# A change to a kernel

A Trainium2 kernel in raw Bass. Each change is traced through the code before it is run; then its result is given, and at the end why.

## The inputs

The reference program's inputs, by name, type and shape:

~~~text
x: float32 [6250, 128]
src: int32 [100000]
dst: int32 [100000]
edge_attr_64: float32 [100000, 64]
edge_type_64: int32 [100000]
edge_weight: float32 [100000]
node_vec: float32 [6250]
L0_gnn_W_node: float32 [128, 128]
L0_gnn_b_node: float32 [128]
L0_gnn_W_edge: float32 [64, 128]
L0_gnn_b_edge: float32 [128]
L0_gnn_lyr_We: float32 [2, 128, 128]
L0_gnn_lyr_be: float32 [2, 128]
L0_gnn_lyr_W: float32 [2, 128, 128]
L0_gnn_att_src: float32 [2, 128]
L0_gnn_att_dst: float32 [2, 128]
L0_gnn_lyr_bias: float32 [2, 128]
L1_gnn_W: float32 [128, 128]
L1_gnn_b: float32 [128]
L2_gnn_rel_table: float32 [64, 128]
L2_gnn_Wq: float32 [128, 128]
L2_gnn_bq: float32 [128]
L2_gnn_Wk: float32 [128, 128]
L2_gnn_bk: float32 [128]
L2_gnn_Wv: float32 [128, 128]
L2_gnn_bv: float32 [128]
L2_gnn_W1: float32 [257, 128]
L2_gnn_b1: float32 [128]
L2_gnn_W2: float32 [128, 1]
L2_gnn_b2: float32 [1]
L2_gnn_time_coeff: float32 []
L3_gnn_W_in: float32 [128, 128]
L3_gnn_b_in: float32 [128]
L3_gnn_W_msg: float32 [128, 128]
L3_gnn_W_ih: float32 [384, 128]
L3_gnn_b_ih: float32 [384]
L3_gnn_W_hh: float32 [384, 128]
L3_gnn_b_hh: float32 [384]
L3_gnn_W_out: float32 [128, 128]
L3_gnn_b_out: float32 [128]
~~~

## The kernel

This version passes the check below. Parts that the changes do not touch are left out, as marked.

~~~python
from contextlib import ExitStack, contextmanager
import numpy as np
import concourse.bass as bass
from concourse import mybir
F32 = mybir.dt.float32
I32 = mybir.dt.int32
BF16 = mybir.dt.bfloat16
ALU = mybir.AluOpType
ACT = mybir.ActivationFunctionType
AX = mybir.AxisListType.X
P = 128
N = 6250
E = 100000
D = 128
BLOCKS = -(-N // P)
QUADS = -(-BLOCKS // 4)
NBP = QUADS * 4
NPAD = NBP * P
GT = 4
GE = GT * P
GROUPS = -(-E // GE)
# ... lines 22 to 31 left out
RING = 4
# ... lines 33 to 35 left out
WCOLS = D + 3
# ... lines 37 to 42 left out
HEADS = 8
HD = D // HEADS
# ... lines 45 to 48 left out
VT = TILES + BLOCKS - 1
ITERS = VT // GT
# ... lines 51 to 57 left out
        self.sem, self.n = sem, 0
# ... lines 59 to 62 left out
def build(nc, A, out):
    top = ExitStack()
    with top:
        def sb(stack, name, shape, dt=F32):
            return stack.enter_context(nc.sbuf_tensor(name, shape, dt))
# ... lines 68 to 70 left out
        def sem(stack, name):
            s = stack.enter_context(nc.semaphore(name))
            used.append(s)
            return s
# ... lines 75 to 85 left out
        iota = sb(top, "iota", [P, P])
        x_n = sb(top, "x_n", [P, NBP * D])
# ... lines 88 to 98 left out
        drel_v = sb(top, "drel_v", [P, VT])
# ... lines 100 to 146 left out
        b_v = load("bv", [P, D], rep(A["L2_gnn_bv"]))
# ... lines 148 to 192 left out
        has_in = sb(top, "has_edges", [P, NBP])
        bkp = sb(top, "bkp", [P, GT * D], BF16)
        ones3 = sb(top, "ones3", [P, P], BF16)
        before = sb(top, "vt_before", [TP, TC], I32)
# ... lines 197 to 227 left out
        with phase() as st:
# ... lines 229 to 253 left out
            mult = sb(st, "mult", [P, GROUPS // SLOTS])
# ... lines 255 to 275 left out
            with nc.Block() as block:
# ... lines 277 to 312 left out
                def _(act):
# ... lines 314 to 320 left out
                    with nc.allow_non_contiguous_dma(reason="one edge of each chunk, small bias columns"):
# ... lines 322 to 324 left out
                        act.dma_start(nv[:, 0:BLOCKS - 1], A["node_vec"][0:(BLOCKS - 1) * P].rearrange("(b p) -> p b", p=P)).then_inc(s_wld, 16)
                        act.dma_start(nv[0:N - (BLOCKS - 1) * P, BLOCKS - 1:BLOCKS],
                                      col(A["node_vec"][(BLOCKS - 1) * P:N])).then_inc(s_wld, 16)
                @block.gpsimd
                def _(pool):
                    g = nc.gpsimd
                    g.iota(giota[:, :], pattern=[[HALF_G, 2]], base=0, channel_multiplier=1).then_inc(s_cp, 1)
                    g.iota(viota[:, :], pattern=[[P, VC]], base=0, channel_multiplier=1).then_inc(s_cp, 1)
                    g.iota(iota_i[:, :], pattern=[[1, P]], base=0, channel_multiplier=0).then_inc(s_cp, 1)
# ... lines 334 to 467 left out
        with phase() as st:
# ... lines 469 to 535 left out
            with nc.Block() as block:
                @block.sync
                def _(sp):
                    sp.dma_start(row(dflat_v[0:1]), pad_i[0:1, 0:1]).then_inc(s_rst, 16)
                    sp.dma_start(row(dflat_v[VT * P + 1:VT * P + 2]), pad_i[0:1, 1:2]).then_inc(s_rst, 16)
                    def bring_x():
                        sp.dma_start(x_n[:, 0:(BLOCKS - 1) * D].rearrange("p (b d) -> p b d", d=D),
                                     A["x"][0:(BLOCKS - 1) * P, :].rearrange("(b p) d -> p b d", p=P)).then_inc(s_x, 16)
                        sp.dma_start(x_n[0:N - (BLOCKS - 1) * P, (BLOCKS - 1) * D:BLOCKS * D],
                                     A["x"][(BLOCKS - 1) * P:N, :]).then_inc(s_x, 16)
# ... lines 546 to 548 left out
                    for i in range(3):
                        sp.dma_start(bkp[i:i + 1, :].rearrange("o (t d) -> o t d", d=D), bk_piece[0:1, i, :].unsqueeze(1).to_broadcast([1, GT, D])).then_inc(s_bkp, 16)
# ... lines 551 to 559 left out
                def _(pool):
                    g = nc.gpsimd
                    g.iota(tcol_i[:, :], pattern=[[1, TC]], base=0, channel_multiplier=TC).then_inc(s_io, 1)
                    g.iota(viota_i, pattern=[[1, VT]], base=0, channel_multiplier=0).then_inc(s_io, 1)
                    g.iota(vch_i[:, :], pattern=[[VR, RC]], base=0, channel_multiplier=1).then_inc(s_io, 1)
                    g.iota(pid_i[:, :], pattern=[[0, 2]], base=0, channel_multiplier=1).then_inc(s_io, 1)
                    keep_gathers(pool, A["x"], KEPT_FIRST, KEPT_PREP - KEPT_FIRST, k_land, k_st)
                @block.tensor
                def _(pe):
# ... lines 569 to 587 left out
                    mm(ps_t[(NT + 1) % 2][:, 0:2], b_node[:, 0:1].to_broadcast([P, P]), att_w[:, 0, :], start=True, stop=True).then_inc(s_wt, 1)
# ... lines 589 to 595 left out
                    mm(ps_t[(NT + 1) % 2][:, 0:D + 2], b_col[:, 0:1].to_broadcast([P, P]), w_gat1[:, :], start=True, stop=True).then_inc(s_wt, 1)
# ... lines 597 to 601 left out
                    mm(ps_t[NT % 2][:, 0:D], b_in[:, 0:1].to_broadcast([P, P]), w_msg[:, :], start=True, stop=True).then_inc(s_wt, 1)
# ... lines 603 to 875 left out
        def landed(name, slots=SLOTS):
            return [top.enter_context(nc.semaphore(f"{name}_landed{k}")) for k in range(slots)]
# ... lines 878 to 886 left out
        def gat_logits(l):
            with phase() as st:
                part = sb(st, f"g{l}_parts", [P, 2, 3, NBP], BF16)
                rest = sb(st, f"g{l}_rest", [P, 2, NBP])
                trow = sb(st, f"g{l}_lo_rows", [P, RING, 2 * GE], BF16)
                oh = sb(st, f"g{l}_oh", [P, RING, 2 * GE], BF16)
# ... lines 893 to 901 left out
                s_part = sem(st, f"g{l}_parts_ready")
# ... lines 903 to 917 left out
                with nc.Block() as block:
                    @block.gpsimd
                    def _(pool):
                        nc.gpsimd.iota(pid_i[:, :], pattern=[[0, 1]], base=0, channel_multiplier=1).then_inc(s_pid, 1)
# ... lines 922 to 926 left out
                    def _(act):
                        act.wait_ge(s_pid, 2)
                        nc.scalar.activation(neg_pid[:, :], pid[:, :], ACT.Copy, scale=-1.0).then_inc(s_pid, 1)
                        act.wait_ge(s_pid, 3)
                        act.sem_inc(s_oh2, RING)
                        def digits(g, k):
                            act.dma_start(trow[:, k % RING, :], lo_rows[bass.ds(g, 1), :].to_broadcast([P, 2 * GE])).then_inc(s_lo[k % RING], 16)
                        def onehot(i, k, more):
# ... lines 935 to 939 left out
                            nc.scalar.activation(oh[:, k, GE:2 * GE], sq[:, k % 2, :], ACT.Relu, scale=-1.0, bias=1.0).then_inc(s_oh2, 1)
# ... lines 941 to 943 left out
                        rounds = GROUPS // RING
# ... lines 945 to 955 left out
                    def _(dve):
                        v = nc.vector
                        def onehot(g, k, r):
                            dve.wait_ge(s_lo[k % RING], r * 16 + 16)
                            dve.wait_ge(s_c, g + 1)
                            v.tensor_scalar(oh[:, k % RING, 0:GE], trow[:, k % RING, 0:GE], pid[:, :], None, ALU.is_equal).then_inc(s_oh, 1)
                        def match(g, k):
                            hi = hi_g[:, :, bass.ds(g * GT, GT)].unsqueeze(3).to_broadcast([P, 2, GT, NBP])
                            dve.wait_ge(s_pick, g + 1)
                            v.tensor_tensor(eq[:, k % 2, :, :, :], iota[:, 0:NBP].unsqueeze(1).unsqueeze(1).to_broadcast([P, 2, GT, NBP]), hi,
                                            ALU.is_equal).then_inc(s_eq, 1)
# ... lines 967 to 974 left out
                        def add(g, k):
                            dve.wait_ge(s_pick, g + 3)
                            v.tensor_tensor(u[:, bass.ds(g * GT, GT)], pick[:, k % 2, 0, :], pick[:, k % 2, 1, :], ALU.add).then_inc(s_u, 1)
# ... lines 978 to 992 left out
                        for a, tab in enumerate(tabs):
                            left = tab[:, :]
                            for i in range(3):
                                v.tensor_copy(part[:, a, i, :], left).then_inc(s_part, 1)
                                n += 1
                                dve.wait_ge(s_part, n)
                                if i < 2:
                                    v.tensor_tensor(rest[:, a, :], left, part[:, a, i, :], ALU.subtract).then_inc(s_part, 1)
                                    n += 1
                                    dve.wait_ge(s_part, n)
# ... lines 1003 to 1021 left out
                    def _(pe):
                        pe.sem_inc(s_c, RING)
                        pe.wait_ge(s_part, 10)
# ... lines 1025 to 1036 left out
        def segment_softmax(name, x, heads, last_max=None, aside=None, kept=None):
            tiles, flat = TILES, dst_flat
            CH = 112
            J = tiles // CH
            R = heads * CH
            W = J * P
            with phase() as st:
# ... lines 1044 to 1067 left out
                s_o = sem(st, name + "_max_back")
# ... lines 1069 to 1074 left out
                with nc.Block() as block:
                    @block.sync
                    def _(sp):
                        def load(t, o):
                            for h in range(heads):
                                sp.dma_start(t[h * CH:(h + 1) * CH, :],
                                             flat[o:o + tiles * P].rearrange("(c i) -> c i", c=CH)).then_inc(s_d, 16)
                                with nc.allow_non_contiguous_dma(reason="one edge of each chunk"):
                                    sp.dma_start(next_dst[h * CH:(h + 1) * CH, 1 - o:2 - o],
                                                 flat[o + W:o + CH * W + 1:W].rearrange("(c i) -> c i", i=1)).then_inc(s_d, 16)
# ... lines 1085 to 1099 left out
                    def _(pe):
# ... lines 1101 to 1114 left out
                        for n, (j, m) in enumerate(parts if last_max is None else parts + parts):
# ... lines 1116 to 1122 left out
                            t.then_inc(s_o, 1)
                    @block.scalar
                    def _(act):
# ... lines 1126 to 1128 left out
                        for n, (j, m) in enumerate(parts):
                            act.wait_ge(s_o, n + 1)
# ... lines 1131 to 1133 left out
                    def _(dve):
# ... lines 1135 to 1142 left out
                        def scan(out, way, init):
                            def rev(ap):
                                return ap[:, ::-1] if way else ap
                            return v.tensor_tensor_scan(rev(out), rev(new[:, way:W + way]), rev(xs), init, ALU.add, ALU.max)
                        for way in range(2):
                            if way == 0:
                                dve.wait_ge(s_d, 4 * 16 * heads)
                                v.tensor_tensor(new[:, 0:W], da, db, ALU.not_equal)
                                link(v.tensor_tensor(new[:, W:W + 1], next_dst[:, 0:1], next_dst[:, 1:2], ALU.not_equal))
                                link(v.tensor_scalar(new, new, -BIG, None, ALU.mult))
                            cut = new[:, way:W + way]
# ... lines 1154 to 1156 left out
                            end = 0 if way else W - 1
# ... lines 1158 to 1179 left out
                        if last_max is not None:
                            v.scalar_tensor_tensor(bw, new[:, 1:W + 1], 0.0, fw, ALU.is_lt, ALU.mult)
                        v.tensor_tensor(xs, xs, fw, ALU.subtract).then_inc(s_m, 1)
                        if last_max is not None:
                            lj = last_max.rearrange("p (c j) -> p c j", j=J)
                            for n, (j, m) in enumerate(parts):
                                dve.wait_ge(s_o, len(parts) + n + 1)
                                v.tensor_copy(lj[:, :, j:j + m], ps_x[(len(parts) + n) % 2][:, 0:m * R].rearrange("p (j r) -> p r j", r=R)).then_inc(s_lc, 1)
                            dve.wait_ge(s_lc, len(parts))
        def rel_softmax():
            CH = P // HEADS
            J = VT // CH
            W = J * P
            LOW = -BIG
            parts = [(j, min(4, J - j)) for j in range(0, J, 4)]
            with phase() as st:
                xs = tmp[:, 0:W]
                cut = acc[:, :].bitcast(BF16)[:, 0:W + 1]
                junk = acc[:, :].bitcast(BF16)[:, W + 2:2 * W + 1]
                one = sb(st, "rel_sm_one", [P, W])[:, :]
                two = score[:, :, :].rearrange("p h t -> p (h t)")
                ends = sb(st, "rel_sm_ends", [P, 4])
                inner = sb(st, "rel_sm_inner", [P, 1])
                rows_ = sb(st, "rel_sm_rows", [1, 4, P])
                first = sb(st, "rel_sm_first", [1, 2, P])
                give = sb(st, "rel_sm_give", [1, 2, P])
                start = sb(st, "rel_sm_start", [P, 2])
# ... lines 1207 to 1212 stand in the diff
                s_xc = sem(st, "rel_sm_turned_copied")
                s_t = sem(st, "rel_sm_ends_ready")
                s_e = sem(st, "rel_sm_ends_turned")
                s_g = sem(st, "rel_sm_given")
                s_s = sem(st, "rel_sm_starts")
                s_m = sem(st, "rel_sm_shifted")
                s_o = sem(st, "rel_sm_turned_back")
                s_oc = sem(st, "rel_sm_exps")
                s_c = sem(st, "rel_sm_chain")
                xj = score[:, :, :].rearrange("p h (c j) -> p (h c) j", j=J)
                with nc.Block() as block:
                    @block.sync
                    def _(sp):
                        with nc.allow_non_contiguous_dma(reason="one edge of each chunk"):
                            for h in range(HEADS):
                                sp.dma_start(cut[h * CH:(h + 1) * CH, W:W + 1], cut_v[W:CH * W + 1:W].rearrange("(c i) -> c i", i=1)).then_inc(s_cut, 16)
                        for h in range(HEADS // 2, HEADS):
# ... lines 1230 to 1236 stand in the diff
                            if n >= 2:
                                pe.wait_ge(s_xc, n - 1)
                            for i in range(m):
                                t = nc.tensor.transpose(ps_x[n % 2][:, i * P:(i + 1) * P], xj[:, :, j + i], ident[:, :])
                            t.then_inc(s_x, 1)
                        pe.wait_ge(s_t, 1)
                        for i in range(4):
                            t = nc.tensor.matmul(ps_e[:, i, :], ends[:, i:i + 1], ident[:, :], start=True, stop=True)
                        t.then_inc(s_e, 1)
# ... lines 1246 to 1249 left out
                        for n, (j, m) in enumerate(parts):
# ... lines 1251 to 1253 left out
                            for i in range(m):
                                t = nc.tensor.transpose(ps_x[n % 2][:, i * P:(i + 1) * P], xs[:, (j + i) * P:(j + i + 1) * P], ident[:, :])
                            t.then_inc(s_o, 1)
                    @block.scalar
                    def _(act):
                        for h in range(HEADS // 2):
                            act.dma_start(cut[h * CH:(h + 1) * CH, 0:W], cut_v[0:CH * W].rearrange("(c i) -> c i", c=CH)).then_inc(s_cut, 16)
                        for n, (j, m) in enumerate(parts):
                            act.wait_ge(s_x, n + 1)
# ... lines 1263 to 1268 stand in the diff
                        act.wait_ge(s_oc, len(parts))
                    @block.vector
                    def _(dve):
                        v = nc.vector
                        c = Count(s_c)
                        def link(ins):
                            dve.wait_ge(s_c, c.inc(ins))
                        def scan(out, x, way, init):
                            def rev(ap):
                                return ap[:, ::-1] if way else ap
                            return v.tensor_tensor_scan(rev(out), rev(cut[:, way:W + way]), rev(x), init, ALU.add, ALU.max)
# ... lines 1280 to 1284 left out
                        dve.wait_ge(s_cut, 16 * 2 * HEADS)
# ... lines 1286 to 1292 left out
                        v.tensor_tensor(ends[:, 3:4], inner[:, :], cut[:, W:W + 1], ALU.min)
                        v.tensor_copy(ends[:, 0:1], one[:, W - 1:W])
# ... lines 1295 to 1311 left out
        def gat_sums(l):
# ... lines 1313 to 1317 left out
            def finish(dve, act, s_ch, s_e):
# ... lines 1319 to 1333 left out
                if l == 0:
                    v.tensor_copy(has_in[:, :], has[:, :])
# ... lines 1336 to 1351 left out
            LOADED = 4
# ... lines 1353 to 1356 left out
            with phase() as st:
                vr = sb(st, f"e{l}_values", [P, LOADED, GT, D])
                oh = sb(st, f"e{l}_oh", [P, RING, GT, P])
                zero = sb(st, f"e{l}_zero", [P, WCOLS])
                wv = tmp[:, :].rearrange("p (s w) -> p s w", w=WCOLS)
                wv4 = wv.rearrange("p (g t) w -> p g t w", t=GT)
                ps_b = ps(st, f"e{l}_psb", [P, BANKS, 512])
                k_land, k_st = keep_sems(st, f"e{l}")
                s_val = [sem(st, f"e{l}_val{k}") for k in range(LOADED)]
                s_zero = sem(st, f"e{l}_zero_ready")
                s_wv = sem(st, f"e{l}_weighted_ready")
                s_o = sem(st, f"e{l}_visits_added")
# ... lines 1369 to 1372 left out
                with nc.Block() as block:
                    @block.gpsimd
                    def _(pool):
                        keep_gathers(pool, gat_src(l), first, live, k_land, k_st, s_o, added)
                    @block.sync
                    def _(sp):
                        def bring(g):
                            if g >= LOADED:
                                sp.wait_ge(s_wv, g + 1 - LOADED)
                            if g >= first:
                                sp.wait_ge(k_st[(g - first) % KEEP], ((g - first) // KEEP + 1) * 16)
                            sp.dma_start(vr[:, g % LOADED, :, :], edge_v[g * P:(g + 1) * P, :].rearrange("p (t d) -> p t d", d=D)).then_inc(s_val[g % LOADED], 16)
# ... lines 1385 to 1393 left out
                    def _(dve):
                        v = nc.vector
                        def step(i, k):
                            n = i * WSLOTS + k
                            if n >= RING:
                                dve.wait_ge(s_o, i * (WSLOTS * GT) + (k + 1 - RING) * GT)
                            if n < GROUPS:
                                dve.wait_ge(s_val[k % LOADED], i * (WSLOTS // LOADED * 16) + (k // LOADED + 1) * 16)
                                w = gx[:, :, bass.ds(n * GT, GT)]
                                v.tensor_copy(wv4[:, k, :, D:WCOLS], w.rearrange("p h t -> p t h"))
                                v.tensor_tensor(wv4[:, k, :, 0:D], vr[:, k % LOADED, :, :], w[:, 0, :].unsqueeze(2).to_broadcast([P, GT, D]), ALU.mult)
                            v.tensor_tensor(oh[:, k % RING, :, :], iota[:, :].unsqueeze(1).to_broadcast([P, GT, P]),
                                            drel_v[:, bass.ds(n * GT, GT)].unsqueeze(2).to_broadcast([P, GT, P]), ALU.is_equal).then_inc(s_wv, 1)
# ... lines 1407 to 1416 left out
                        dve.wait_ge(s_tk, BLOCKS)
                        finish(dve, None, s_fin, s_e)
                    @block.tensor
                    def _(pe):
                        for i in range(0, ITERS // RING):
                            for k in range(RING):
# ... lines 1423 to 1428 left out
                                pe.wait_ge(s_wv, n + 1)
                                for t in range(GT):
                                    bank, slot = banks[k % 2 * GT + t], slots[k % 2 * GT + t]
                                    nc.tensor.matmul(ps_b[:, bass.ds(bank, 1), 0:WCOLS].rearrange("p o d -> p (o d)"), oh[:, k, t, :],
                                                     wv[:, bass.ds(slot, 1), :].rearrange("p o d -> p (o d)"),
                                                     start=False, stop=True, skip_group_check=True).then_inc(s_o, 1)
                    @block.scalar
                    def _(act):
# ... lines 1437 to 1440 left out
                        for b in range(BLOCKS):
                            n = act.value_load(ends_row[0:1, b:b + 1], min_val=1, max_val=VT)
                            act.wait_ge(s_o, n)
# ... lines 1444 to 1449 left out
        def add_bias(v, b, q):
            part = blocks3(x_n)[:, q * 4:q * 4 + 4, :]
# ... lines 1452 to 1454 left out
        def norm_nodes(name, gather_in, w, width, stores, take_act, take_dve, begin=None, fetch=None):
            with phase() as st:
# ... lines 1457 to 1489 left out
                with nc.Block() as block:
# ... lines 1491 to 1514 left out
                    def _(act):
# ... lines 1516 to 1518 left out
                        for q in range(QUADS + 3):
                            if q < QUADS:
                                act.wait_ge(s_nm, q + 1)
                                for j in range(4):
                                    b = q * 4 + j
                                    if b < 4 * QUADS:
                                        m = f(junk[:, j, :], blk(x_n, b), ACT.Square, bias=nm[:, b:b + 1], accum_out=var[:, b:b + 1])
                                m.then_inc(s_sq, 1)
                                act.wait_ge(s_sq, q + 1)
                                f(four(sd, q), four(var, q), ACT.Sqrt, bias=eps_c[:, :], scale=1.0 / D).then_inc(s_sd, 1)
# ... lines 1529 to 1536 left out
                    def _(pool):
                        for q in range(QUADS):
                            pool.wait_ge(s_r, 2 * q + 2)
                            for j in range(4):
                                b = q * 4 + j
                                m = nc.gpsimd.tensor_scalar(blk(x_n, b), blk(x_n, b), sd[:, b:b + 1], off[:, b:b + 1], ALU.mult, ALU.add)
                            m.then_inc(s_x, 1)
                    @block.tensor
                    def _(pe):
                        for q in range(QUADS + 1):
                            if q < QUADS:
# ... lines 1548 to 1550 left out
                                for j in range(4):
                                    m = nc.tensor.transpose(ps_a[q % 2][:, j * P:(j + 1) * P], blk(x_n, q * 4 + j), ident[:, :])
# ... lines 1553 to 1574 left out
        def gat_in(dve, v, q, tot, blk, s_in):
            for j in range(4):
                b = q * 4 + j
                v.scalar_tensor_tensor(blk(x_n, b), blk(tmp, b), of_self[:, b:b + 1], blk(x_n, b), ALU.mult, ALU.add).then_inc(s_in, 1)
            dve.wait_ge(s_in, q * 4 + 4)
            for j in range(4):
                b = q * 4 + j
                m = v.scalar_tensor_tensor(blk(x_n, b), blk(acc, b), of_sum[:, b:b + 1], blk(x_n, b), ALU.mult, ALU.add,
                                           accum_out=tot[:, b:b + 1])
            return m
        def gcn_in(dve, v, q, tot, blk, s_in):
            for j in range(4):
                b = q * 4 + j
                m = v.scalar_tensor_tensor(blk(x_n, b), blk(acc, b), dis[:, b:b + 1], blk(x_n, b), ALU.mult, ALU.add,
                                           accum_out=tot[:, b:b + 1])
            return m
        def rel_in(dve, v, q, tot, blk, s_in):
            a4 = acc[:, q * 4 * D:(q + 1) * 4 * D].rearrange("p (b d) -> p b d", d=HD)
            v.tensor_tensor(a4, a4, wide(zrel[:, q * 4 * HEADS:(q + 1) * 4 * HEADS], HD), ALU.mult).then_inc(s_in, 1)
            dve.wait_ge(s_in, q + 1)
            for j in range(4):
                b = q * 4 + j
                m = v.scalar_tensor_tensor(blk(x_n, b), blk(acc, b), 1.0, blk(x_n, b), ALU.mult, ALU.add,
                                           accum_out=tot[:, b:b + 1])
            return m
        def rel_begin(eng, v, s_pre, s_act):
            if v is None:
                return
            v.tensor_scalar(zrel[:, :], zrel[:, :], 1e-30, None, ALU.max).then_inc(s_pre, 1)
            eng.wait_ge(s_pre, 1)
            v.reciprocal(zrel[:, :], zrel[:, :]).then_inc(s_pre, 1)
            eng.wait_ge(s_pre, 2)
        def gcn_take(dve, v, q, ps_c, gsb, s_eva, s_ch):
            return v.tensor_tensor(acc[:, q * 4 * D:(q + 1) * 4 * D].rearrange("p (j d) -> p j d", d=D), ps_c[:, :, 0:D],
# ... lines 1609 to 1626 stand in the diff
                for k in range(2):
                    body(i * 2 + k, k, lambda d: True)
            for q in range(whole * 2, QUADS):
                body(q, q % 2, lambda d: q + d < QUADS)
        def ggn_edges():
            with phase() as st:
                rows = sb(st, f"ggn_rows", [P, SLOTS, GT, D])
                oh = sb(st, f"ggn_oh", [P, 2, GT, P])
                ps_o = [ps(st, f"ggn_pso{i}", [P, 512]) for i in range(2)]
# ... lines 1636 to 1638 left out
                s_o = sem(st, f"ggn_sums_done")
# ... lines 1640 to 1650 left out
                with nc.Block() as block:
                    @block.gpsimd
                    def _(pool):
                        pool.sem_inc(s_o, RING)
                        gather_rows(pool, rows, ggn_tab, s_row, s_o)
# ... lines 1656 to 1659 left out
                    def _(dve):
                        v_ = nc.vector
                        def front(v, k):
                            for t in range(GT):
                                col_ = bass.ds(v * GT + t, 1)
                                i = v_.tensor_scalar(oh[:, k % 2, t, :], iota[:, :], dst_tab[:, col_], None, ALU.is_equal)
                            i.then_inc(s_oh, 1)
                        def back(v, k):
                            b = dve.value_load(blk_row[0:1, bass.ds(v, 1)], min_val=0, max_val=BLOCKS - 1)
                            dve.wait_ge(s_acc, v + 2)
                            dve.wait_ge(s_o, v + 1 + RING)
                            ab = acc[:, bass.ds(b * D, D)]
# ... lines 1672 to 1711 left out
                    def _(pe):
                        for q in range(QUADS + 2):
                            if q < QUADS:
                                if q >= 2:
                                    pe.wait_ge(s_xT, q - 1)
                                for j in range(4):
                                    m = nc.tensor.transpose(ps_a[q % 2][:, j * P:(j + 1) * P], x_n[:, (q * 4 + j) * D:(q * 4 + j + 1) * D], ident[:, :])
# ... lines 1719 to 1731 left out
                        for i in range(0, V // RING):
                            for k in range(RING):
# ... lines 1734 to 1739 left out
                                for t in range(GT):
                                    m = nc.tensor.matmul(ps_o[k % 2][:, 0:D], oh[:, k % 2, t, :], rows[:, bass.ds(slot, 1), t, :].rearrange("p o d -> p (o d)"),
                                                         start=(t == 0), stop=(t == GT - 1))
                                m.then_inc(s_o, 1)
        def gcn_edges():
            with phase() as st:
                rows = sb(st, "gcn_rows", [P, SLOTS, GT, D])
                oh = sb(st, "gcn_oh", [P, 2, GT, P])
# ... lines 1748 to 1766 left out
                s_o = sem(st, "gcn_sums_done")
# ... lines 1768 to 1777 left out
                with nc.Block() as block:
                    @block.gpsimd
                    def _(pool):
                        pool.sem_inc(s_o, RING)
# ... lines 1782 to 1786 left out
                    def _(act):
# ... lines 1788 to 1792 left out
                        def digits(n, k):
                            act.dma_start(dig[:, k, 0:GE], d_rows[bass.ds(n, 1), :].to_broadcast([P, GE])).then_inc(s_dig[k], 16)
                            act.dma_start(dig[:, k, GE:2 * GE], t_rows[bass.ds(n, 1), :].to_broadcast([P, GE])).then_inc(s_dig[k], 16)
                        def static(i, k, more):
                            n = i * RING + k
                            act.wait_ge(s_ohr, n + 1)
                            act.dma_start(oh_dram[bass.ds(n * P, P), :], oh2[:, k, :]).then_inc(s_ost[k], 16)
# ... lines 1800 to 1802 left out
                            f(nvv[:, bass.ds(n * GT, GT), :], ps_n[k % 2], ACT.Copy).then_inc(s_nvc, 1)
# ... lines 1804 to 1816 left out
                        f(tm_v[:, :], tm_v[:, :], ACT.Tanh, scale=half_rtc[:, :]).then_inc(s_th, 1)
# ... lines 1818 to 1820 left out
                    def _(dve):
# ... lines 1822 to 1836 left out
                        def back(n, k):
                            b = dve.value_load(blk_row[0:1, bass.ds(n, 1)], min_val=0, max_val=BLOCKS - 1)
                            dve.wait_ge(s_acc, n + 2)
                            dve.wait_ge(s_o, n + 1 + RING)
# ... lines 1841 to 1845 left out
                        def static(i, k):
# ... lines 1847 to 1852 left out
                            v.tensor_scalar(oh2[:, k, GE:2 * GE], dig[:, k, GE:2 * GE], pid[:, 1:2], None, ALU.is_equal).then_inc(s_ohr, 1)
# ... lines 1854 to 1873 left out
                        v.tensor_tensor(tm_v[:, :].unsqueeze(2), nvv[:, :, 0:1], tm_v[:, :].unsqueeze(2), ALU.subtract).then_inc(s_tm, 1)
# ... lines 1875 to 1882 left out
                    def _(pe):
                        mm = nc.tensor.matmul
                        pe.sem_inc(s_acc, 2)
                        def body(n, k):
# ... lines 1887 to 1894 left out
                            m.then_inc(s_o, 1)
# ... lines 1896 to 1927 left out
        def ggn_gates():
            with phase() as st:
# ... lines 1930 to 1963 left out
                with nc.Block() as block:
# ... lines 1965 to 2046 left out
                    def _(act):
# ... lines 2048 to 2062 left out
                        for q in range(QUADS):
# ... lines 2064 to 2066 left out
                            f(er[:, :], ps_r[q % 2][:, :], ACT.Tanh, bias=half_rz[:, 0:1], scale=0.5).then_inc(s_e, 1)
# ... lines 2068 to 2070 left out
                            f(ez[:, q % 2, :], ps_z[q % 2][:, :], ACT.Tanh, bias=half_rz[:, 1:2], scale=0.5).then_inc(s_e, 1)
# ... lines 2072 to 2080 left out
                        nc.scalar.activation(sd[:, :], var[:, :], ACT.Sqrt, bias=eps_c[:, :], scale=1.0 / D).then_inc(s_sd, 1)
                        act.wait_ge(s_r, 2)
                        for b in range(PARTS[1][0] * 4, PARTS[1][1] * 4):
                            xb = x_n[:, b * D:(b + 1) * D]
                            nc.scalar.activation(xb, xb, ACT.Identity, scale=sd[:, b:b + 1], bias=off[:, b:b + 1]).then_inc(s_y[1], 1)
# ... lines 2086 to 2092 left out
                    def _(sp):
                        n = 0
                        for i in range(5):
                            for k, (first, last) in enumerate(PARTS):
# ... lines 2097 to 2101 left out
                                if blocks == 4:
                                    sp.dma_start(out[q * 4 * P:(q * 4 + 4) * P, :].rearrange("(b p) d -> p b d", p=P),
                                                 x_n[:, q * 4 * D:(q * 4 + 4) * D].rearrange("p (b d) -> p b d", d=D)).then_inc(s_done, 16)
                                else:
                                    sp.dma_start(out[(BLOCKS - 1) * P:N, :], x_n[0:N - (BLOCKS - 1) * P, (BLOCKS - 1) * D:BLOCKS * D]).then_inc(s_done, 16)
# ... lines 2107 to 2134 left out
        def rel_scores():
            with phase() as st:
                rows = sb(st, "s_rows", [P, RING, GT, 2 * D])
                oh = sb(st, "s_oh", [P, RING, 2 * GE], BF16)
# ... lines 2139 to 2175 left out
                def rounds(eng, body):
# ... lines 2177 to 2181 left out
                with nc.Block() as block:
# ... lines 2183 to 2190 left out
                    def _(sp):
                        def onehots(n):
                            sp.dma_start(oh[:, n % RING, :], oh_dram[n * P:(n + 1) * P, :]).then_inc(s_oh[n % RING], 16)
# ... lines 2194 to 2204 left out
                    def _(dve):
# ... lines 2206 to 2217 left out
                        def messages(i, k, d):
# ... lines 2219 to 2221 left out
                            v.scalar_tensor_tensor(gc[:, :], ga[:, h, :], 1.0, tm_v[:, bass.ds(n * GT, GT)], ALU.add, ALU.mult).then_inc(s_gc, 1)
# ... lines 2223 to 2228 left out
                        def scores(i, k):
# ... lines 2230 to 2236 left out
                            v.tensor_reduce(score[:, :, bass.ds(n * GT, GT)].rearrange("p h t -> p t h"),
                                            pq[:, :, :].rearrange("p t (h d) -> p t h d", d=HD), AX, ALU.add).then_inc(s_sc, 1)
# ... lines 2239 to 2250 left out
                    def _(pe):
# ... lines 2252 to 2263 left out
                        def queries(i, k, d):
# ... lines 2265 to 2268 left out
                            for t, b in enumerate(blocks):
                                for p_ in range(3):
                                    m = mm(ps_q[:, t, :], oh[:, s, T[t]], q_parts[p_][:, bass.ds(b * D, D)], start=(p_ == 0), stop=(p_ == 2))
# ... lines 2272 to 2308 left out
                        rounds(pe, body)
                    @block.scalar
                    def _(act):
                        f = nc.scalar.activation
                        def scaled(i, k, d):
# ... lines 2314 to 2318 left out
                            for t in range(GT):
                                m = f(hm[:, h, t, :], ps_r[h][:, t, D:2 * D], ACT.Copy, scale=tm_v[:, bass.ds(n * GT + t, 1)])
                            m.then_inc(s_hr, 1)
                        def gate(i, k, d):
                            n, s, _ = at(i, k, d)
                            act.wait_ge(s_z, n + 1)
                            f(ga[:, s % 2, :], gz[:, s % 2, :], ACT.Tanh, scale=0.5, bias=half_b2[:, :]).then_inc(s_g, 1)
# ... lines 2326 to 2367 left out
        def rel_sums():
            W = D + HEADS
            with phase() as st:
                vr = sb(st, "r_values", [P, RING, GT, D])
                oh = sb(st, "r_oh", [P, RING, GT, P])
                wv = sb(st, "r_wv", [P, RING, GT, W])
                zero = sb(st, "r_zero", [P, W])
                ps_b = ps(st, "r_psb", [P, BANKS, 512])
                s_val = [sem(st, f"r_val{k}") for k in range(RING)]
                s_zero = sem(st, "r_zero_ready")
                s_we = sem(st, "r_weights_ready")
                s_wv = sem(st, "r_weighted_ready")
                s_o = sem(st, "r_visits_added")
                s_ev = sem(st, "r_banks_free")
                s_tk = sem(st, "r_blocks_taken")
                rounds = ITERS // RING
                with nc.Block() as block:
                    @block.sync
                    def _(sp):
                        def bring(n, k):
                            sp.dma_start(vr[:, k, :, :], edge_v[bass.ds(n * P, P), :].rearrange("p (t d) -> p t d", d=D)).then_inc(s_val[k], 16)
                        for k in range(RING):
# ... lines 2390 to 2408 stand in the diff
                        v = nc.vector
# ... lines 2410 to 2430 stand in the diff
                        for i in range(0, rounds):
                            for k in range(RING):
                                n = i * RING + k
                                if k % 2 == 0:
# ... lines 2435 to 2441 stand in the diff
                    @block.scalar
                    def _(act):
                        f = nc.scalar.activation
                        act.wait_ge(s_zero, 1)
                        for k in range(BANKS):
                            f(ps_b[:, k, 0:W], zero[:, :], ACT.Copy).then_inc(s_ev, 1)
                        for b in range(BLOCKS):
                            n = act.value_load(ends_row[0:1, b:b + 1], min_val=1, max_val=VT)
                            act.wait_ge(s_o, n)
                            f(acc[:, b * D:(b + 1) * D], ps_b[:, b % BANKS, 0:D], ACT.Copy)
                            f(zrel[:, b * HEADS:(b + 1) * HEADS], ps_b[:, b % BANKS, D:W], ACT.Copy).then_inc(s_tk, 1)
                            act.wait_ge(s_tk, b + 1)
                            f(ps_b[:, b % BANKS, 0:W], zero[:, :], ACT.Copy).then_inc(s_ev, 1)
                        act.wait_ge(s_ev, BANKS + BLOCKS)
# ... lines 2456 to 2466 left out
        score = sb(rel, "score", [P, HEADS, VT])
        zrel = sb(rel, "zrel", [P, NBP * HEADS])
        with ExitStack() as spare:
            rest = sb(spare, "q_rest", [P, 2, 4, D])
            s_r1 = top.enter_context(nc.semaphore("q_pieces"))
            norm_nodes("reln", gcn_in, w_xq[:, :, :].rearrange("p a d -> p (a d)"), 2 * D,
                       [(rel_tab[:, 0:D], x_n), (rel_tab[:, D:2 * D], None)], rel_take_act, rel_take_dve)
# ... lines 2474 to 2501 left out
~~~

## The check

Each version is built for the chip and then run in the instruction-level simulator with its race detector on. The run must end, and the outputs must be finite and agree with the reference within bounds. A version can fail by a data race, a semaphore race, a deadlock, NaN or inf, wrong values, a read of memory that it has not written, or a refusal by the build. The simulator fills memory that was never written with NaN and refuses most reads of bytes that still belong to an earlier tile.

## Change 1, to the kernel above

~~~diff
--- before.py
+++ after.py
@@ -1207,6 +1207,9 @@
                 ps_x = [ps(st, f"rel_sm_psx{i}", [P, 512]) for i in range(2)]
                 ps_e = ps(st, "rel_sm_pse", [1, 4, P])
                 ps_s = ps(st, "rel_sm_pss", [P, 2])
+                bias_part = sb(st, "value_bias", [P, BIAS_RUN, D])
+                s_bp = sem(st, "value_bias_rows_ready")
+                s_ba = sem(st, "value_bias_rows_added")
                 s_cut = sem(st, "rel_sm_cuts_in")
                 s_in = sem(st, "rel_sm_inner_cut")
                 s_x = sem(st, "rel_sm_turned")
@@ -1230,7 +1233,7 @@
                             sp.dma_start(cut[h * CH:(h + 1) * CH, 0:W], cut_v[0:CH * W].rearrange("(c i) -> c i", c=CH)).then_inc(s_cut, 16)
                     @block.gpsimd
                     def _(pool):
-                        value_bias(pool, st)
+                        value_bias_add(pool, bias_part, s_bp, s_ba)
                     @block.tensor
                     def _(pe):
                         for n, (j, m) in enumerate(parts):
@@ -1263,6 +1266,7 @@
                             nc.scalar.activation(xs[:, j * P:(j + m) * P], ps_x[n % 2][:, 0:m * P], ACT.Copy).then_inc(s_xc, 1)
                         act.wait_ge(s_cut, 16 * 2 * HEADS)
                         nc.scalar.activation(junk, cut[:, 1:W], ACT.Copy, accum_out=inner[:, :]).then_inc(s_in, 1)
+                        value_bias_rows(act, bias_part, s_bp, s_ba)
                         for n, (j, m) in enumerate(parts):
                             act.wait_ge(s_o, n + 1)
                             nc.scalar.activation(xj[:, :, j:j + m], ps_x[n % 2][:, 0:m * P].rearrange("p (j r) -> p r j", r=P), ACT.Exp).then_inc(s_oc, 1)
@@ -1609,18 +1613,21 @@
                                    wide(dis[:, q * 4:q * 4 + 4], D), ALU.mult)
         def ggn_take(dve, v, q, ps_c, gsb, s_eva, s_ch):
             return v.tensor_tensor(gsb, ps_c[:, :, 0:D], bias_ggn[:, :].unsqueeze(1).to_broadcast([P, 4, D]), ALU.add)
-        def value_bias(pool, st):
-            RUN = 7
-            part = sb(st, "value_bias", [P, RUN, D])
-            s_p = sem(st, "value_bias_chain")
-            for i in range(BLOCKS // RUN):
-                for j in range(RUN):
-                    b = i * RUN + j
-                    nc.gpsimd.tensor_scalar(part[:, j, :], b_v[:, :], has_in[:, b:b + 1], None, ALU.mult).then_inc(s_p, 1)
-                pool.wait_ge(s_p, (i + 1) * (RUN + 1) - 1)
-                x7 = x_n[:, i * RUN * D:(i + 1) * RUN * D].rearrange("p (b d) -> p b d", d=D)
-                nc.gpsimd.tensor_tensor(x7, x7, part[:, :, :], ALU.add).then_inc(s_p, 1)
-                pool.wait_ge(s_p, (i + 1) * (RUN + 1))
+        BIAS_RUN = 7
+        def value_bias_rows(act, part, s_part, s_added):
+            for i in range(BLOCKS // BIAS_RUN):
+                if i >= 1:
+                    act.wait_ge(s_added, i)
+                for j in range(BIAS_RUN):
+                    b = i * BIAS_RUN + j
+                    m = nc.scalar.activation(part[:, j, :], b_v[:, :], ACT.Copy, scale=has_in[:, b:b + 1])
+                m.then_inc(s_part, 1)
+        def value_bias_add(pool, part, s_part, s_added):
+            for i in range(BLOCKS // BIAS_RUN):
+                pool.wait_ge(s_part, i + 1)
+                x7 = x_n[:, i * BIAS_RUN * D:(i + 1) * BIAS_RUN * D].rearrange("p (b d) -> p b d", d=D)
+                nc.gpsimd.tensor_tensor(x7, x7, part[:, :, :], ALU.add).then_inc(s_added, 1)
+            pool.wait_ge(s_added, BLOCKS // BIAS_RUN)
         def quads(eng, body, lead):
             whole = (QUADS - lead) // 2
             for i in range(0, whole):
@@ -2390,19 +2397,18 @@
                             bring(k, k)
                         for i in range(1, rounds):
                             for k in range(RING):
-                                sp.wait_ge(s_wv, i * RING + (k + 1 - RING))
+                                sp.wait_ge(s_wv, (i * RING + k - RING) // 2 + 1)
                                 bring(i * RING + k, k)
                     @block.gpsimd
                     def _(pool):
                         def weights(i, k):
                             n = i * RING + k
                             if i > 0:
-                                pool.wait_ge(s_o, i * (RING * GT) + (k + 1 - RING) * GT)
-                            nc.gpsimd.tensor_copy(wv[:, k, :, D:W], score[:, :, bass.ds(n * GT, GT)].rearrange("p h t -> p t h")).then_inc(s_we, 1)
-                        for k in range(RING):
-                            weights(0, k)
-                        for i in range(1, rounds):
-                            for k in range(RING):
+                                pool.wait_ge(s_o, i * (RING * GT) + (k + 2 - RING) * GT)
+                            nc.gpsimd.tensor_copy(wv[:, k:k + 2, :, D:W].rearrange("p k t h -> p (k t) h"),
+                                                  score[:, :, n * GT:(n + 2) * GT].rearrange("p h t -> p t h")).then_inc(s_we, 1)
+                        for i in range(0, rounds):
+                            for k in range(0, RING, 2):
                                 weights(i, k)
                     @block.vector
                     def _(dve):
@@ -2410,21 +2416,21 @@
                         def step(i, k):
                             n = i * RING + k
                             if i > 0:
-                                dve.wait_ge(s_o, i * (RING * GT) + (k + 1 - RING) * GT)
-                            v.tensor_tensor(oh[:, k, :, :], iota[:, :].unsqueeze(1).to_broadcast([P, GT, P]),
-                                            drel_v[:, bass.ds(n * GT, GT)].unsqueeze(2).to_broadcast([P, GT, P]), ALU.is_equal)
+                                dve.wait_ge(s_o, i * (RING * GT) + (k + 2 - RING) * GT)
+                            v.tensor_tensor(oh[:, k:k + 2, :, :].rearrange("p k t e -> p (k t) e"), iota[:, :].unsqueeze(1).to_broadcast([P, 2 * GT, P]),
+                                            drel_v[:, n * GT:(n + 2) * GT].unsqueeze(2).to_broadcast([P, 2 * GT, P]), ALU.is_equal)
                             dve.wait_ge(s_val[k], i * 16 + 16)
-                            dve.wait_ge(s_we, n + 1)
-                            v.tensor_tensor(wv[:, k, :, 0:D].rearrange("p t (h d) -> p t h d", h=HEADS),
-                                            vr[:, k, :, :].rearrange("p t (h d) -> p t h d", h=HEADS),
-                                            wv[:, k, :, D:W].unsqueeze(3).to_broadcast([P, GT, HEADS, HD]), ALU.mult).then_inc(s_wv, 1)
+                            dve.wait_ge(s_val[k + 1], i * 16 + 16)
+                            dve.wait_ge(s_we, n // 2 + 1)
+                            v.tensor_tensor(wv[:, k:k + 2, :, 0:D].rearrange("p k t (h d) -> p (k t) h d", h=HEADS),
+                                            vr[:, k:k + 2, :, :].rearrange("p k t (h d) -> p (k t) h d", h=HEADS),
+                                            wv[:, k:k + 2, :, D:W].rearrange("p k t h -> p (k t) h").unsqueeze(3).to_broadcast([P, 2 * GT, HEADS, HD]),
+                                            ALU.mult).then_inc(s_wv, 1)
                         v.memset(zero[:, :], 0.0).then_inc(s_zero, 1)
                         v.memset(acc[:, BLOCKS * D:NBP * D], 0.0)
                         v.memset(zrel[:, BLOCKS * HEADS:NBP * HEADS], 0.0)
-                        for k in range(RING):
-                            step(0, k)
-                        for i in range(1, rounds):
-                            for k in range(RING):
+                        for i in range(0, rounds):
+                            for k in range(0, RING, 2):
                                 step(i, k)
                     @block.tensor
                     def _(pe):
@@ -2435,7 +2441,7 @@
                                     newest = pe.value_load(blkv_row[0:1, bass.ds(n * GT + (2 * GT - 1), 1)], min_val=0, max_val=BLOCKS - 1)
                                     banks = several(mybir.EngineType.PE, bank_row[0:1, bass.ds(n * GT, 2 * GT)], BANKS - 1)
                                     pe.wait_ge(s_ev, newest + 1)
-                                pe.wait_ge(s_wv, n + 1)
+                                    pe.wait_ge(s_wv, n // 2 + 1)
                                 for t, bank in enumerate(banks[0:GT] if k % 2 == 0 else banks[GT:2 * GT]):
                                     nc.tensor.matmul(ps_b[:, bass.ds(bank, 1), 0:W].rearrange("p o d -> p (o d)"), oh[:, k, t, :], wv[:, k, t, :],
                                                      start=False, stop=True, skip_group_check=True).then_inc(s_o, 1)
~~~

### Trace

1. The hunks in order.
 - 1207: `rel_softmax` allocates `bias_part` [P, BIAS_RUN, D] and two semaphores, `s_bp` and `s_ba`.
 - 1230: gpsimd runs `value_bias_add` instead of `value_bias`.
 - 1263: scalar runs `value_bias_rows` after the `inner` accumulation and before its `s_o` loop.
 - 1609: `value_bias` becomes two functions sharing `part`; `s_p` goes.
 - 2390: in `rel_sums`, sync's wait on `s_wv` counts pairs, and `weights` copies two slots per instruction.
 - 2410: DVE's `step` handles two slots and increments `s_wv` once per pair.
 - 2435: PE's wait on `s_wv` moves under `if k % 2 == 0`.

2. Space and names. The removed function took `part` as `[P, RUN, D]` with RUN = 7 from the same `st`; `bias_part` has the same 7 * 128 * 4 = 3584 bytes per partition, so there is no growth. One semaphore is replaced by two. `BIAS_RUN` sits in the body of `build`, textually after `def rel_softmax`, and is a free variable there. The printed driver code, such as the `norm_nodes` call for `reln`, comes after all of these definitions, so the name is bound once `rel_softmax` is called from that region. The call line itself is left out.

3. Operands of `nc.scalar.activation(part[:, j, :], b_v[:, :], ACT.Copy, scale=has_in[:, b:b + 1])`. Input is [P, 128] fp32, output [P, 128] fp32, scale a [P, 1] SBUF pointer. The Trainium skill, on ScalarE's activation tables, has ACTIVATE compute func(scale * in + bias) with scale as an immediate or a per-partition pointer. The result is b_v * has_in in fp32, as the old `tensor_scalar` with `ALU.mult` gave. Who writes the inputs? `b_v` is a top-level load, and `has_in` is copied in `finish` for l == 0. The old Pool code read both in this same Block, but the reader is now a different engine. Both are top-level tensors written in other phases, and no printed line of this Block writes them.

4. The handshake, with BLOCKS = ceil(6250 / 128) = 49, hence 7 runs of 7.
 - i = 0: scalar writes rows 0..6 with no wait, and the last raises `s_part` to 1. Pool passes `wait_ge(s_part, 1)`, adds into x_n blocks 0..6, and raises `s_added` to 1.
 - i = 3: scalar waits `s_added` >= 3, so Pool's read of run 2 is over. It writes blocks 21..27, and `s_part` becomes 4. Pool waits 4.
 - i = 6: scalar waits 6 and writes blocks 42..48. Pool waits 7, adds, then waits `s_added` >= 7.

 Each semaphore has one incrementing engine, so no wait can be met by a stranger's increment.

5. Does one increment on the seventh activation cover the first six? The Trainium skill (PSUM page) calls the ScalarE queue strict FIFO and says an engine-attached update fires on completion. The seven are the same engine's ordinary instructions with the same shape, and none depends on another. The kernel also publishes groups this way: `m.then_inc(s_hr, 1)` follows four `f(hm[:, h, t, :], ...)` calls. The FIFO statement carries this, so Pool sees all seven rows.

6. The old Pool code waited after each run; is a removed wait missed? Successive Pool adds touch disjoint 7-block ranges of `x_n`, and none reads another's output. Rewriting `part` is guarded by `act.wait_ge(s_added, i)`. Core-to-core staleness would need a Pool instruction reading partitions another core wrote in the previous one; here no add reads a Pool result.

7. Can the scalar queue now stall a cycle? `value_bias_rows` waits only on Pool, and Pool's function waits only on `s_part`. The `s_in` increment that the vector queue may need is issued before the rows. The `s_o` Exp activations come afterwards, merely later. PE's `s_xc` comes from scalar's first loop, also earlier. No edge runs from Pool back to PE or DVE, so the chain ends.

8. `rel_sums` shapes. RING = 4, GT = 4, W = 136. `wv[:, k:k + 2, :, D:W]` has k stride 4 * 136 and t stride 136, so `(k t)` merges into count 8, stride 136. Pool's output is [P, 8, 8]; `score[:, :, n * GT:(n + 2) * GT]` turned to `p t h` is [P, 8, 8] too. The one-hot is [P, 8, 128] on all three operands. The product is [P, 8, 8, 16]: output strides 136, 16, 1; `vr` strides 128, 16, 1; the weight broadcasts with step 0 on the last dim. That is three free dims, within the three 3-D patterns the Trainium skill's DVE operand page gives for a tensor-tensor layout. Operands are SBUF, so Pool stays clear of PSUM. The new loops are Python ranges, so plain slices have constant bounds.

9. Slot reuse. PE raises `s_o` by 4 per step.
 - Pool and DVE at i = 1, k = 0 wait 16 + (0 + 2 - 4) * 4 = 8, which is steps 0 and 1, the users of slots 0 and 1.
 - At i = 1, k = 2 they wait 16, all four steps.
 - At i = 10, k = 2 they wait 160, through step 39, whose slot is 3.

 The Trainium skill's tensor page has MATMULs finish in program order, so a count names its steps. PE's read of the pair itself follows DVE's `s_wv`, so Pool's overwrite of the weight columns also follows DVE's read of them.

10. Producer counts. Pool raises `s_we` once per pair; DVE waits n // 2 + 1: n = 0 gives 1, n = 2 gives 2, n = 4 gives 3. Both `s_val[k]` and `s_val[k + 1]` are awaited at i * 16 + 16 before `vr[:, k:k + 2]` is read. Sync at i = 1 waits 1, 1, 2, 2 for k = 0..3; at i = 10 it waits 19, 19, 20, 20. Pair 19 is steps 36 and 37, the last readers of slots 0 and 1. So a load never overtakes its reader, and each slot has one DMA in flight per semaphore value.

11. PE at odd k has no `s_wv` wait; is slot k ready? The even step waits n // 2 + 1, and that increment is on the product writing both slots. The one-hot for both slots is issued just before on the same DVE queue, which is strict FIFO, and its output is not overwritten by the product. At n = 5 the wait made at n = 4, value 3, covers steps 4 and 5.

12. Circular waits. The first pair needs loads 0 and 1, issued without a wait, and `s_we` = 1 from Pool with no wait. PE then runs steps 0 and 1, which frees DVE and Pool for i = 1. `newest` already looked eight visits ahead, so the bank condition is unaltered and needs only earlier blocks finished. The final pair feeds the last matmuls, from which scalar's `s_o` counts are met. PE's number of increments is unchanged.

13. No fault remains. The riskiest new access is PE's read of `oh` and `wv` at odd k, closed by `pe.wait_ge(s_wv, n // 2 + 1)` at the even step; next is Pool's read of `bias_part`, closed by `pool.wait_ge(s_part, i + 1)`. What could still upset this lies in lines left out. The forecast is that the version passes.

Verdict before the run: it passes the check (chance of passing: 90 in 100).

### Result

The version passed the check. It also gave the right result on a Trainium2 chip.

## Why change 1 passed

A near version was refused by the build:

~~~text
AssertionError: ran out of SBUF while allocating tensor value_bias (dt.float32[128, 2, 7, 128]); need 7168B, have 5592B (base=223752, top=229344)
  line 2505, in kernel: build(nc, args, out)
  line 2481, in build: rel_softmax()
  line 1210, in rel_softmax: bias_part = sb(st, "value_bias", [P, 2, BIAS_RUN, D])
  line 67, in sb: return stack.enter_context(nc.sbuf_tensor(name, shape, dt))
~~~

From that version to this one:

~~~diff
--- before.py
+++ after.py
@@ -1208,5 +1208,5 @@
                 ps_e = ps(st, "rel_sm_pse", [1, 4, P])
                 ps_s = ps(st, "rel_sm_pss", [P, 2])
-                bias_part = sb(st, "value_bias", [P, 2, BIAS_RUN, D])
+                bias_part = sb(st, "value_bias", [P, BIAS_RUN, D])
                 s_bp = sem(st, "value_bias_rows_ready")
                 s_ba = sem(st, "value_bias_rows_added")
@@ -1617,9 +1617,9 @@
         def value_bias_rows(act, part, s_part, s_added):
             for i in range(BLOCKS // BIAS_RUN):
-                if i >= 2:
-                    act.wait_ge(s_added, i - 1)
+                if i >= 1:
+                    act.wait_ge(s_added, i)
                 for j in range(BIAS_RUN):
                     b = i * BIAS_RUN + j
-                    m = nc.scalar.activation(part[:, i % 2, j, :], b_v[:, :], ACT.Copy, scale=has_in[:, b:b + 1])
+                    m = nc.scalar.activation(part[:, j, :], b_v[:, :], ACT.Copy, scale=has_in[:, b:b + 1])
                 m.then_inc(s_part, 1)
         def value_bias_add(pool, part, s_part, s_added):
@@ -1627,5 +1627,5 @@
                 pool.wait_ge(s_part, i + 1)
                 x7 = x_n[:, i * BIAS_RUN * D:(i + 1) * BIAS_RUN * D].rearrange("p (b d) -> p b d", d=D)
-                nc.gpsimd.tensor_tensor(x7, x7, part[:, i % 2, :, :], ALU.add).then_inc(s_added, 1)
+                nc.gpsimd.tensor_tensor(x7, x7, part[:, :, :], ALU.add).then_inc(s_added, 1)
             pool.wait_ge(s_added, BLOCKS // BIAS_RUN)
         def quads(eng, body, lead):
~~~

The easiest place to break was the scratch that the weighted bias rows pass through, on space and on reuse. The near version allocated `[P, 2, BIAS_RUN, D]`: 2 * 7 * 128 * 4 = 7168 bytes per partition. The message gives 5592 left, so the build refused it, short by 1576.

This version's `bias_part = sb(st, "value_bias", [P, BIAS_RUN, D])` takes 3584 bytes, the size of the removed `part`, within the 5592 left. That limit comes from the message.

One buffer then needs a tighter guard. With two halves, run i could wait for `s_added` at i - 1. Now every run rewrites the bytes that Pool read for the run before, so scalar needs `if i >= 1:` with `act.wait_ge(s_added, i)`. With the one buffer and the old wait, run 1 could overwrite rows while Pool reads run 0 (not run). That rule comes from the code.

In the other direction `pool.wait_ge(s_part, i + 1)` holds Pool back. The PSUM page calls the ScalarE queue strict FIFO and says engine-attached updates fire on completion, so the seventh activation's increment covers all seven.

In `rel_sums`, pairing holds because PE's wait for `n // 2 + 1` at even k covers both slots. The simulator run and the separate chip run each passed.

The trace in hindsight. Steps 2 and 4 decided it: 3584 bytes as before, and the one-buffer handshake counted to `s_added` = 7; step 11 closed the paired slots.

Step 6, "here no add reads a Pool result", is false: each add reads `x_n`, which Pool's `tensor_scalar` in `norm_nodes` writes in an earlier Block. No add reads another add's output, which is what its argument needs.

Step 7, "Pool's function waits only on `s_part`", is false: it ends with `pool.wait_ge(s_added, BLOCKS // BIAS_RUN)`. Pool's own adds meet that wait, so the argument against a cycle stands.

Step 12, "looked eight visits ahead", is false: the offset `2 * GT - 1` is 7, the last of the pair's eight visits.

Step 2 left open where `rel_softmax` is called. The message's stack shows the call reached with `BIAS_RUN` bound, and the build went through. Step 12 leaned on the unprinted contents of `blkv_row` and `bank_row`; the run ended.

To carry over. When a multiplied bias is handed from one engine to another through a scratch buffer, add up the buffer's bytes against the space left, and check that the writer's wait matches the number of copies: with one copy, run i must wait for the reader's run i - 1 to be counted.
